# A change to a kernel

A Trainium2 kernel in raw Bass. Each change is traced through the code before it is run; then its result is given, and at the end why.

## The inputs

From the reference program:

~~~python
kernel_name = 'mk_prb_d4_jaxref_r8_2caa55'
~~~

The reference program's inputs, by name, type and shape:

~~~text
L0_attn_x: float32 [1, 2048, 128]
L0_attn_ln_g: float32 [128]
L0_attn_ln_b: float32 [128]
L0_attn_W_in: float32 [128, 512]
L0_attn_conv_w: float32 [256, 4]
L0_attn_conv_b: float32 [256]
L0_attn_W_x: float32 [256, 40]
L0_attn_W_dt: float32 [8, 256]
L0_attn_b_dt: float32 [256]
L0_attn_A_log: float32 [256, 16]
L0_attn_Dskip: float32 [256]
L0_attn_W_out: float32 [256, 128]
L0_ffn_w_gate: float32 [352, 128]
L0_ffn_w_up: float32 [352, 128]
L0_ffn_w_down: float32 [128, 352]
L1_attn_Wq: float32 [128, 128]
L1_attn_bq: float32 [128]
L1_attn_Wk: float32 [128, 128]
L1_attn_bk: float32 [128]
L1_attn_Wv: float32 [128, 128]
L1_attn_bv: float32 [128]
L1_attn_Wa: float32 [128, 1]
L1_attn_ba: float32 [1]
L1_attn_Wb: float32 [128, 1]
L1_attn_bb: float32 [1]
L1_attn_Wg: float32 [128, 128]
L1_attn_bg: float32 [128]
L1_attn_Wo: float32 [128, 128]
L1_attn_bo: float32 [128]
L1_ffn_router_w: float32 [8, 128]
L1_ffn_W1: float32 [8, 128, 512]
L1_ffn_b1: float32 [8, 512]
L1_ffn_W2: float32 [8, 512, 128]
L1_ffn_b2: float32 [8, 128]
L2_attn_Wq: float32 [128, 128]
L2_attn_bq: float32 [128]
L2_attn_Wk: float32 [128, 128]
L2_attn_bk: float32 [128]
L2_attn_Wv: float32 [128, 128]
L2_attn_bv: float32 [128]
L2_ffn_w_gate: int32 [384, 128]
L2_ffn_w_up: int32 [384, 128]
L2_ffn_w_down: int32 [128, 384]
L3_attn_Wq: float32 [128, 128]
L3_attn_bq: float32 [128]
L3_attn_Wk: float32 [128, 128]
L3_attn_bk: float32 [128]
L3_attn_Wv: float32 [128, 128]
L3_attn_bv: float32 [128]
L3_attn_Wo: float32 [128, 128]
L3_attn_bo: float32 [128]
L3_attn_m: float32 [16]
L3_ffn_w_gate: int32 [384, 128]
L3_ffn_w_up: int32 [384, 128]
L3_ffn_w_down: int32 [128, 384]
~~~

## The kernel

This version passes the check below. Parts that the changes do not touch are left out, as marked.

~~~python
import numpy as np
import concourse.bass as bass
from concourse import mybir
from contextlib import ExitStack
F32 = mybir.dt.float32
BF16 = mybir.dt.bfloat16
F32R = mybir.dt.float32r
I32 = mybir.dt.int32
U32 = mybir.dt.uint32
ALU = mybir.AluOpType
ACT = mybir.ActivationFunctionType
AX = mybir.AxisListType
P = 128
T = 2048
TILES = T // P
BLK = 512
NBLK = T // BLK
TPB = BLK // P
# ... lines 19 to 28 left out
    def sb(self, name, shape, dt=F32):
        return self.stack.enter_context(self.nc.sbuf_tensor(f"{self.name}_{name}", shape, dt))
# ... lines 31 to 36 left out
def keep_clock(nc, S, bank, n):
    for _ in range(n):
        nc.tensor.transpose(bank[:, 0:P], S.ident[:, :], S.ident[:, :])
# ... lines 40 to 43 left out
def blk(b):
    return bass.ts(b, BLK)
# ... lines 46 to 49 left out
class FfnWeights:
    def __init__(self, nc, S, W, layers, ph, banks):
        self.nc, self.S, self.W, self.layers, self.banks = nc, S, W, layers, banks
# ... lines 53 to 55 left out
    def sync(self, sp):
        for n, layer in enumerate(self.layers):
            for i, w in enumerate(("w_gate", "w_up")):
                sp.dma_start(self.raw[:, n, i, :, :], self.W[f"L{layer}_ffn_{w}"].rearrange("(f p) d -> p f d", p=P)).then_inc(self.loaded, 16)
            sp.dma_start(self.raw[:, n, 2, :, :], self.W[f"L{layer}_ffn_w_down"].rearrange("p (f d) -> p f d", f=HT)).then_inc(self.loaded, 16)
    def scalar_cast(self, act, n):
        act.wait_ge(self.loaded, 48 * len(self.layers))
        self.nc.scalar.activation(self.wf[:, n // 3, n % 3, :, :], self.raw[:, n // 3, n % 3, :, :], ACT.Copy).then_inc(self.cast, 1)
    def tensor(self, pe, n):
# ... lines 65 to 67 left out
        for f in range(HT):
            last = self.nc.tensor.transpose(self.banks[n % len(self.banks)][:, bass.ts(f, P)], self.wf[:, n // 3, n % 3, f, :], self.S.ident[:, :])
        last.then_inc(self.turned, 1)
    def scalar(self, act, n):
# ... lines 72 to 74 left out
        self.nc.scalar.activation(dst, self.banks[n % len(self.banks)][:, 0:HID], ACT.Copy, scale=1.0 if n % 3 < 2 else QSCALE).then_inc(self.copied, 1)
DI, DS, DC, DR = 256, 16, 4, 8
JT = DI // P
FF0 = 352
FT0 = 3
Q16 = 16
FP4_MAGIC = 1.5 * 2.0 ** 22
# ... lines 82 to 87 stand in the diff
    for i, make in enumerate((
            lambda: nc.vector.tensor_reduce(amax, src, AX.X, ALU.max, apply_absolute_value=True),
            lambda: nc.vector.tensor_scalar(scale, amax, 1.0 / 6.0, 1e-12, ALU.mult, ALU.max),
            lambda: nc.vector.reciprocal(inv, scale),
# ... lines 92 to 96 left out
def fp4_round(nc, pool, tmp, steps, ready, n):
# ... lines 98 to 102 left out
    nc.gpsimd.tensor_tensor(a, a, scale.unsqueeze(2).broadcast_to(list(a.shape)), ALU.mult).then_inc(ready, 1)
def layer0_phases(nc, S, W):
    with Phase(nc, "l0") as big:
        XM = big.sb("XM", [P, DC - 1 + T + 13])
        UC = big.sb("UC", [P, JT, T])
# ... lines 108 to 119 stand in the diff
        negA = big.sb("negA", [P, JT, DS])
        diagD = big.sb("diagD", [P, JT, P])
        wraw = big.sb("wraw", [P, 9 * P])
        wgT = big.sb("wgT", [P, 2, FF0])
        wdT = big.sb("wdT", [P, FT0, P])
# ... lines 125 to 129 left out
        bc_rows = nc.dram_tensor("bc_rows", (2 * DS, T), F32, kind="Internal").ap()
        third = cols[:, 8:9]
        xqT = UC[:, 0, :]
        zeroed, ln_loaded, cw_loaded, win_loaded, proj_loaded, ffn_loaded, rest_loaded = (
            big.sem(n) for n in ("zeroed", "ln_loaded", "cw_loaded", "win_loaded", "proj_loaded", "ffn_loaded", "rest_loaded"))
        RING, CRING, HRING = 5, 3, 4
# ... lines 136 to 138 left out
        KIND = "DPDPTGGTGGTGTGTG" + "TGTGTGTGTTGTGTTG" + 2 * "TGTGTTGTGTGTTGTG"
        LAST = STEPS - 1
        number = lambda n: KIND[:n].count(KIND[n])
        by_pe = [n for n in range(STEPS) if KIND[n] in "TG"]
        turns = lambda n: sum(m < n for m in by_pe)
        BC = DR + DS
        GROUP = [slice(0, TPB), slice(TPB, TILES)]
        with Phase(nc, "l0s") as ph:
            W2, SHIFT = JT * BLK, 16
            HW = BLK + 4 * SHIFT
            PADS = (STEPS - 1) // RING * SHIFT
            SPOT = JT * HW
            HCS = PADS + RING * SPOT
            ring = ph.sb("ring", [P, HCS + CRING * W2])
            pair = lambda at: ring[:, at:at + W2].rearrange("p (j t) -> p j t", j=JT)
            def h(n):
                at = PADS + n % RING * SPOT - n // RING * SHIFT
                return ring[:, at:at + SPOT].rearrange("p (j t) -> p j t", j=JT)[:, :, 0:BLK]
            hc = [pair(HCS + i * W2) for i in range(CRING)]
            c_rest = ph.sb("c_rest", [P, T + 16])
            b_all = ph.sb("b_all", [P, HRING * BLK + 16])
            c_wide = [v[:, 2 + at:2 + at + 2 * BLK].rearrange("p (s t) -> p s t", s=2)
                      for v in (c_rest, S.XF) for at in (0, 2 * BLK)]
            b_wide = [b_all[:, 2 + i * BLK:2 + (i + 1) * BLK] for i in range(HRING)]
            q_of = [pair(PADS), pair(PADS + SPOT)] + [S.OUTF[:, i * W2:(i + 1) * W2].rearrange("p (j t) -> p j t", j=JT) for i in range(2)]
            ln_of = [pair(PADS + 2 * SPOT), hc[1]] + [DTU[:, :, blk(b)] for b in (2, 3)]
# ... lines 165 to 167 left out
            bT = wins[:, :, :].rearrange("p k d -> p (k d)")[:, 0:TILES * BC].rearrange("p (n c) -> p n c", c=BC)
# ... lines 169 to 178 left out
            stats = ph.sb("stats", [P, TILES, 6])
            mv = ph.sb("mv", [P, TILES, 2])
            sd, rstd, v2, sd2, g2, shift2 = (ph.sb(n, [P, TILES]) for n in ("sd", "rstd", "v2", "sd2", "g2", "shift2"))
# ... lines 182 to 187 left out
            (u_done, u_ready, z_done, z_ready, dbc_done, dbc_ready, dt_done, abs_ready, max_ready, ex_ready, q_ready, ln_ready, series, softened,
             dt_ready, dtu_ready, expd, negA_ready, diagD_ready) = (
                ph.sem(n) for n in ("u_done", "u_ready", "z_done", "z_ready", "dbc_done", "dbc_ready", "dt_done", "abs_ready", "max_ready",
                                    "ex_ready", "q_ready", "ln_ready", "series", "softened", "dt_ready", "dtu_ready", "expd", "negA_ready", "diagD_ready"))
            bc_stored = [ph.sem(f"bc_stored{b}") for b in range(NBLK)]
            decay = lambda n, j: S.bank[2 * (n % 2) + j]
            bank_b, bank_t, bank_y = S.bank[4], S.bank[5], S.bank[6:8]
            y_of = lambda k, j: bank_y[k // 2][:, (k % 2 * JT + j) * P:(k % 2 * JT + j + 1) * P]
            b_spread, bu_dve, bu_pool, decay_ready, h_ready, hc_ready, y_added, gated = (
                ph.sem(n) for n in ("b_spread", "bu_dve", "bu_pool", "decay_ready", "h_ready", "hc_ready", "y_added", "gated"))
            gate_turned, gate_kept, rows_turned, rows_kept = (ph.sem(n) for n in ("gate_turned", "gate_kept", "rows_turned", "rows_kept"))
            last_ready, b_turned, b_kept, dtu_turned, dtu_kept, dtu_late, weighted, diag_ready, bu_turned = (
                ph.sem(n) for n in ("last_ready", "b_turned", "b_kept", "dtu_turned", "dtu_kept", "dtu_late", "weighted", "diag_ready", "bu_turned"))
# ... lines 201 to 206 stand in the diff
                @block.sync
# ... lines 208 to 219 stand in the diff
                            if KIND[n] == "P":
                                i = number(n)
                                if i >= HRING:
                                    sp.wait_ge(bu_pool, i - HRING + 1)
                                sp.dma_start(b_wide[i % HRING], bc_rows[n % DS:n % DS + 1, block_of(n)].broadcast_to([P, BLK])).then_inc(b_loaded[i % HRING], 16)
                    col = lambda w, j: W["L0_attn_" + w][j * P:(j + 1) * P].rearrange("(p a) -> p a", a=1)
                    sp.dma_start(cw[0:1, :], W["L0_attn_conv_w"].rearrange("(a d) k -> a (d k)", a=1)).then_inc(cw_loaded, 16)
                    sp.dma_start(win[:, :], W["L0_attn_W_in"]).then_inc(win_loaded, 16)
                    for i, w in enumerate(("ln_g", "ln_b")):
                        sp.dma_start(cols[:, i:i + 1], col(w, 0)).then_inc(ln_loaded, 16)
                    for i, w in enumerate(("conv_b", "b_dt")):
# ... lines 231 to 237 stand in the diff
                        sp.dma_start(wraw[:, 3 * i * P:(3 * i + 2) * P].rearrange("p (f d) -> p f d", f=2),
                                     src[0:2 * P, :].rearrange("(f p) d -> p f d", p=P)).then_inc(ffn_loaded, 16)
                        sp.dma_start(wraw[0:FF0 - 2 * P, (3 * i + 2) * P:(3 * i + 3) * P], src[2 * P:FF0, :]).then_inc(ffn_loaded, 16)
                    sp.dma_start(down, W["L0_ffn_w_down"]).then_inc(ffn_loaded, 16)
# ... lines 242 to 254 left out
                def _(pe):
                    def turn(b):
# ... lines 257 to 259 left out
                        for k in range(TPB):
                            last = nc.tensor.transpose(S.bank[5][:, bass.ts(k, P)], S.TMPT[:, b * TPB + k, :], S.ident[:, :])
# ... lines 262 to 273 left out
                    def gate_in(b):
                        for i in range(2):
                            if b:
                                pe.wait_ge(z_ready, 2 * (b - 1) + i + 1)
                            for k in range(2):
                                at = DC - 1 + b * BLK + (2 * i + k) * P
                                last = nc.tensor.matmul(S.bank[2 + i][:, k * DI:(k + 1) * DI], XM[:, at:at + P], win[:, DI:2 * DI],
                                                        start=True, stop=True)
# ... lines 282 to 299 stand in the diff
                            pe.wait_ge(xm_ready, NBLK)
                        else:
                            pe.wait_ge(w_copied, i)
                        for f in range(FT0):
                            n = min(P, FF0 - f * P)
                            if i < 2:
                                last = nc.tensor.transpose(S.bank[5][:, f * P:f * P + P], wraw[:, (3 * i + f) * P:(3 * i + f + 1) * P], S.ident[:, :])
                            else:
# ... lines 308 to 326 stand in the diff
                        else:
                            pe.wait_ge(dtu_late, b - 1)
                        if i:
                            pe.wait_ge(bu_dve, KIND[:b * DS or DS // 2].count("D"))
# ... lines 331 to 336 left out
                        bank = bank_b if i else bank_t
                        for k in range(2):
                            for j in range(JT):
                                at = b * BLK + (2 * i + k) * P
                                last = nc.tensor.transpose(bank[:, (k * JT + j) * P:(k * JT + j + 1) * P], DTU[:, j, at:at + P], S.ident[:, :])
                        last.then_inc(dtu_turned, 1)
                    def turn_input(n):
                        i = number(n)
                        pe.wait_ge(weighted, i + 1)
                        for j in range(JT):
                            pe.wait_ge(h_ready, JT * (n - 2) + j + 1)
                            for k in range(TPB):
                                last = nc.tensor.transpose(decay(n, j)[:, bass.ts(k, P)], buT[i % 2][:, k, j * P:(j + 1) * P], S.ident[:, :])
                            last.then_inc(bu_turned, 1)
                    def spread_input(n):
                        i = number(n)
# ... lines 353 to 360 left out
                    def add_y(n):
                        if n % DS == 0:
                            if n:
                                pe.wait_ge(gated, n // DS)
                            else:
                                pe.wait_ge(max_ready, JT * NBLK)
                                pe.wait_ge(diagD_ready, 1)
                            for k in range(TPB):
                                for j in range(JT):
                                    at = n // DS * BLK + k * P
                                    nc.tensor.matmul(y_of(k, j), UC[:, j, at:at + P], diagD[:, j, :], start=(k % 2 == 0 and j == 0), stop=False)
# ... lines 372 to 375 left out
                        for k in range(TPB):
                            for j in range(JT):
                                last = nc.tensor.matmul(y_of(k, j), hc[n % CRING][:, j, bass.ts(k, P)], S.ident[:, :],
                                                        start=False, stop=(n % DS == DS - 1 and k % 2 == 1 and j == JT - 1), is_transpose=True)
                        last.then_inc(y_added, 1)
                    def turn_gated(b, i):
# ... lines 382 to 385 left out
                        for k in range(2):
                            for j in range(JT):
                                last = nc.tensor.transpose(bank_t[:, (2 * j + k) * P:(2 * j + k + 1) * P],
# ... lines 389 to 426 left out
                    for n in range(STEPS + 1):
                        if n + 2 < STEPS and KIND[n + 2] == "T":
# ... lines 429 to 436 left out
                        if n and (n < DS or n % DS != 1):
                            if n > DS and n % DS == 2:
                                add_y(n - 2)
                            if n == STEPS - 1:
                                pe.wait_ge(rows_kept, NBLK - 1)
                                keep_clock(nc, S, bank_t, 14)
# ... lines 443 to 448 left out
                    keep_clock(nc, S, bank_t, 9)
                @block.scalar
                def _(act):
                    def deviations(i):
                        rows = GROUP[i]
                        act.wait_ge(moments_ready, i + 1)
                        nc.scalar.activation(sd[:, rows], mv[:, rows, 1], ACT.Sqrt, bias=S.eps[:, 0:1]).then_inc(sd_ready, 1)
                        act.wait_ge(v2_ready, i + 1)
                        nc.scalar.activation(sd2[:, rows], v2[:, rows], ACT.Sqrt, bias=S.eps[:, 0:1]).then_inc(sd2_ready, 1)
# ... lines 458 to 465 left out
                        if b == 0:
                            act.wait_ge(ln_loaded, 32)
                        nc.scalar.activation(XM[:, DC - 1 + b * BLK:DC - 1 + (b + 1) * BLK], S.bank[5][:, :], ACT.Identity,
                                             bias=b_col, scale=g_col).then_inc(xm_ready, 1)
# ... lines 470 to 476 stand in the diff
                            act.wait_ge(z_done, 2 * b + i + 1)
# ... lines 478 to 484 stand in the diff
                            nc.scalar.activation(DTU[:, j, blk(b)], S.bank[6 + j][:, :], ACT.Abs, bias=b_dt[j]).then_inc(abs_ready, 1)
                    def exponent(b):
                        act.wait_ge(abs_ready, JT * (b + 1))
                        nc.scalar.activation(DTU[:, :, blk(b)], DTU[:, :, blk(b)], ACT.Exp, scale=-1.0).then_inc(ex_ready, 1)
                    def square(b):
                        act.wait_ge(ex_ready, b + 1)
                        act.wait_ge(zeroed, 4)
                        nc.scalar.activation(q_of[b], DTU[:, :, blk(b)], ACT.Square, bias=third[:, 0:1], scale=3.0 ** -0.5).then_inc(q_ready, 1)
                    def logarithm(b):
# ... lines 494 to 496 left out
                        nc.scalar.activation(ln_of[b], DTU[:, :, blk(b)], ACT.Ln, bias=S.one_col[:, 0:1]).then_inc(ln_ready, 1)
                    def keep_weight(i):
                        act.wait_ge(w_turned, i + 1)
                        if i < 2:
                            nc.scalar.activation(wgT[:, i, :], S.bank[5][:, 0:FF0], ACT.Copy).then_inc(w_copied, 1)
                        else:
                            nc.scalar.activation(wdT[:, 0:2, :], S.bank[5][:, 0:2 * P].rearrange("p (f d) -> p f d", f=2), ACT.Copy)
                            nc.scalar.activation(wdT[0:96, 2, :], S.bank[5][0:96, 2 * P:3 * P], ACT.Copy).then_inc(w_copied, 1)
                    def forget(n, j):
# ... lines 506 to 508 left out
                                act.wait_ge(h_ready, JT * by_pe[i - 2] + j + 1)
                        elif n >= 2:
                            act.wait_ge(h_ready, JT * (n - 2) + j + 1)
                        if n % DS == 0 and j == 0:
                            act.wait_ge(dt_ready, n // DS + 1)
# ... lines 514 to 520 stand in the diff
                            act.wait_ge(dt_ready, 3)
                        elif b:
                            act.wait_ge(bu_turned, JT * turns((b - 1) * DS))
                        for i in range(2):
                            act.wait_ge(dtu_turned, 2 * b + i + 1)
                            nc.scalar.activation(dtuT[b % 2][:, 2 * i:2 * i + 2, :], (bank_b if i else bank_t)[:, :].rearrange("p (k c) -> p k c", k=2),
                                                 ACT.Copy).then_inc(dtu_kept, 1)
                    def weight(n):
                        i = number(n)
                        if i >= 2:
                            act.wait_ge(bu_turned, JT * (turns([m for m in by_pe if KIND[m] == "T"][i - 2]) + 1))
                        act.wait_ge(b_kept, 1)
                        act.wait_ge(dtu_kept, 2 * (n // DS + 1))
                        for k in range(TPB):
                            last = nc.scalar.activation(buT[i % 2][:, k, :], dtuT[n // DS % 2][:, k, :], ACT.Identity,
                                                        scale=bT[:, n // DS * TPB + k, DR + n % DS:DR + n % DS + 1])
                        last.then_inc(weighted, 1)
                    def keep_gated(b, i):
                        act.wait_ge(gate_turned, 2 * b + i + 1)
                        at = b * BLK + i * 2 * P
                        nc.scalar.activation(DTU[:, :, at:at + 2 * P], bank_t[:, :].rearrange("p (j c) -> p j c", j=JT), ACT.Copy).then_inc(gate_kept, 1)
                    def keep_rows(b):
                        act.wait_ge(rows_turned, b + 1)
                        nc.scalar.activation(xqT[:, blk(b)], bank_t[:, :], ACT.Copy).then_inc(rows_kept, 1)
# ... lines 545 to 571 left out
                    nc.scalar.activation(negA[:, :, :], alog[:, :, :], ACT.Copy, scale=-1.0).then_inc(negA_ready, 1)
# ... lines 573 to 617 left out
                def _(pool):
                    def keep_norm(b):
                        pool.wait_ge(normed, b + 1)
                        pool.wait_ge(normed2, b + 1)
                        rows = slice(b * TPB, (b + 1) * TPB)
# ... lines 623 to 626 left out
                    def scaled_u(b):
                        pool.wait_ge(dt_ready, b + 1)
                        nc.gpsimd.tensor_tensor(DTU[:, :, blk(b)], DT[:, :, blk(b)], UC[:, :, blk(b)], ALU.mult).then_inc(dtu_ready, 1)
                    def input_of(n):
# ... lines 631 to 640 left out
                        nc.gpsimd.tensor_tensor(h(n)[:, :, :], DTU[:, :, block_of(n)], wide(b_wide[i % HRING]), ALU.mult).then_inc(bu_pool, 1)
# ... lines 642 to 650 left out
                    def diagonal(n):
# ... lines 652 to 657 left out
                        row = bT[:, n // DS * TPB:(n // DS + 1) * TPB, DR + n % DS:DR + n % DS + 1]
# ... lines 659 to 672 left out
                    nc.gpsimd.tensor_tensor(w3, wa, tw[1].unsqueeze(2).broadcast_to(list(wa.shape)), ALU.mult).then_inc(wq_ready, 1)
# ... lines 674 to 691 left out
                def _(dve):
# ... lines 693 to 704 left out
                    def second_variance(i):
                        rows = GROUP[i]
                        dve.wait_ge(sd_ready, i + 1)
                        nc.vector.reciprocal(rstd[:, rows], sd[:, rows]).then_inc(norm_steps, 1)
                        dve.wait_ge(norm_steps, 4 * i + 1)
                        nc.vector.tensor_tensor(v2[:, rows], mv[:, rows, 1], rstd[:, rows], ALU.mult).then_inc(norm_steps, 1)
                        dve.wait_ge(norm_steps, 4 * i + 2)
                        nc.vector.tensor_tensor(v2[:, rows], v2[:, rows], rstd[:, rows], ALU.mult).then_inc(v2_ready, 1)
                    def second_gain(i):
                        rows = GROUP[i]
                        dve.wait_ge(sd2_ready, i + 1)
                        nc.vector.reciprocal(g2[:, rows], sd2[:, rows]).then_inc(norm_steps, 1)
                        dve.wait_ge(norm_steps, 4 * i + 3)
                        nc.vector.tensor_tensor(g2[:, rows], g2[:, rows], rstd[:, rows], ALU.mult).then_inc(norm_steps, 1)
                        dve.wait_ge(norm_steps, 4 * i + 4)
                        nc.vector.scalar_tensor_tensor(shift2[:, rows], mv[:, rows, 0], -1.0, g2[:, rows], ALU.mult, ALU.mult).then_inc(gains_ready, 1)
# ... lines 721 to 731 left out
                    def positive(b):
                        for j in range(JT):
                            dve.wait_ge(abs_ready, JT * b + j + 1)
                            nc.vector.tensor_scalar(DT[:, j, blk(b)], S.bank[6 + j][:, :], b_dt[j], 0.0, ALU.add, ALU.max).then_inc(max_ready, 1)
                    def power_series(b):
                        dve.wait_ge(q_ready, b + 1)
                        nc.vector.scalar_tensor_tensor(q_of[b], q_of[b], 13.0 / 16.0, DTU[:, :, blk(b)], ALU.add, ALU.mult).then_inc(series, 1)
# ... lines 739 to 742 left out
                    def add_soft(b):
                        dve.wait_ge(softened, b + 1)
                        dve.wait_ge(max_ready, JT * (b + 1))
                        nc.vector.tensor_tensor(DT[:, :, blk(b)], DT[:, :, blk(b)], q_of[b], ALU.add).then_inc(dt_ready, 1)
                    def scaled_u(b):
# ... lines 748 to 754 stand in the diff
                            dve.wait_ge(dtu_late, n // DS - 1)
                        if n >= RING:
                            dve.wait_ge(hc_ready, n - RING + 1)
                        nc.vector.tensor_tensor(h(n)[:, :, :], DTU[:, :, block_of(n)], wide(bank_b[:, :]), ALU.mult).then_inc(bu_dve, 1)
                    def scan(n, j):
                        i = number(n)
# ... lines 761 to 811 left out
                    for j in range(JT):
                        last = nc.vector.tensor_scalar(diagD[:, j, :], S.ident[:, :], dskip[j], None, ALU.mult)
# ... lines 814 to 845 left out
        with Phase(nc, "l0f") as ph:
            UT = 2
            NU, UW, SETS = TILES // UT, UT * P, 3
# ... lines 849 to 872 left out
            with ph.block() as block:
# ... lines 874 to 877 left out
                def _(dve):
# ... lines 879 to 884 left out
                    def scales(u):
# ... lines 886 to 899 left out
                        for k in range(UT):
                            t = u * UT + k
                            nc.vector.scalar_tensor_tensor(ha[i][:, k, :, :], blocks(up_bank(t)[:, 0:FF0]), FP4_NUDGE,
                                                           inv[i][:, k, :].unsqueeze(2).broadcast_to([P, NQ, Q16]), ALU.mult, ALU.mult).then_inc(a_ready, 1)
# ... lines 904 to 914 left out
                def _(pool):
                    for u in range(NU):
# ... lines 917 to 923 left out
                        nc.gpsimd.tensor_tensor(a, a, scale[i][:, :, :].unsqueeze(3).broadcast_to([P, UT, NQ, Q16]), ALU.mult).then_inc(hq_ready, 1)
                @block.tensor
                def _(pe):
# ... lines 927 to 937 left out
                    def turn(u):
# ... lines 939 to 944 left out
                        for f in range(FT0):
# ... lines 946 to 949 left out
                            for k in range(UT):
                                at = f % 2 * UW + k * P
# ... lines 952 to 984 left out
                def _(act):
# ... lines 986 to 995 left out
                    def store(u):
                        act.wait_ge(out_done, u + 1)
                        nc.scalar.activation(S.OUTF[:, unit(u)], out_cols, ACT.Copy).then_inc(out_ready, 1)
                    def keep(u):
# ... lines 1000 to 1003 left out
                        nc.scalar.activation(hqT[u % 2][0:FF0 - 2 * P, 2, :], bank_co[0:FF0 - 2 * P, 0:UW], ACT.Copy).then_inc(hqT_ready, 1)
                    def keep_last():
                        for i in range(2):
                            act.wait_ge(last_turned, i + 1)
                            at = (NBLK - 1) * BLK + i * 2 * P
                            nc.scalar.activation(DTU[:, :, at:at + 2 * P], (bank_co if i else bank_ab)[:, :].rearrange("p (j c) -> p j c", j=JT),
                                                 ACT.Copy).then_inc(last_kept, 1)
# ... lines 1011 to 1034 left out
NE, FFE = 8, 512
FE = FFE // P
CAP = -(-T * 5 // (NE * 4))
# ... lines 1038 to 1065 left out
def layer1_phases(nc, S, W):
    with Phase(nc, "l1") as big:
# ... lines 1068 to 1070 left out
        row = lambda w: w.rearrange("(a p) -> a p", a=1)
        with Phase(nc, "l1at") as att:
# ... lines 1073 to 1088 left out
            with Phase(nc, "l1m") as ph:
                flat = lambda a: a.rearrange("p k d -> p (k d)")
                wall = E.wall[:, :, :, :].rearrange("p e i f -> p (e i f)")
                at = 0
# ... lines 1093 to 1124 left out
                number, first = (ph.sb(n, [P, CH, NE]) for n in ("number", "first"))
                ohb = ph.sb("ohb", [P, CH, NE], BF16)
                LEAST = 2.0 ** -60
                before = ph.sb("before", [P, P])
                zero = ExpertZero(nc, S, E, ph, hid, S.bank[4:6], S.bank[6])
                bank_b, bank_g, bank_gt, bank_pt, bank_r = (S.bank[i] for i in (7, 2, 3, 5, 7))
# ... lines 1131 to 1138 left out
                (b_turned, b_ready, ab_ready, ey_ready, squared, summed, ln_ready, lss_ready, la_steps, la_ready, rn_ready, beta_ready, g_done, g_ready,
                 dif_ready, g_turned, gT_ready, e_ready, bg_ready, k_ready, kb_ready, kd_ready, v_ready, kbg_ready) = (
                    ph.sem(n) for n in ("b_turned", "b_ready", "ab_ready", "ey_ready", "squared", "summed", "ln_ready", "lss_ready", "la_steps", "la_ready",
# ... lines 1142 to 1159 left out
                with ph.block() as block:
                    @block.sync
                    def _(sp):
# ... lines 1163 to 1167 left out
                        for n, c, width in cols:
                            sp.dma_start(brow[0:1, c:c + width], row(W["L1_attn_b" + n])).then_inc(brow_loaded, 16)
# ... lines 1170 to 1175 left out
                        sp.dma_start(E.b2[:, :, :], W["L1_ffn_b2"].unsqueeze(0).broadcast_to([P, NE, P])).then_inc(E.zero_loaded, 16)
                        sp.dma_start(KD[:, 0, :], row(W["L1_attn_bo"]).broadcast_to([P, P])).then_inc(E.zero_loaded, 16)
                        for h in range(HEADS):
                            sp.dma_start(S.mwide[h * HD:(h + 1) * HD, 0:1], row(W["L3_attn_m"])[:, h:h + 1].broadcast_to([HD, 1])).then_inc(m_loaded, 16)
# ... lines 1180 to 1205 left out
                    def _(pool):
# ... lines 1207 to 1244 left out
                        nc.gpsimd.tensor_tensor(E.b2[:, :, :], E.b2[:, :, :], KD[:, 0:1, :].broadcast_to([P, NE, P]), ALU.add).then_inc(E.b2_ready, 1)
                        pool.wait_ge(E.b2_ready, 1)
                        def unit_keys(q):
                            rows = quads(q)
                            nc.gpsimd.tensor_tensor(K[:, rows, :], K[:, rows, :], rn[:, rows].unsqueeze(2).broadcast_to([P, TPB, P]), ALU.mult).then_inc(k_ready, 1)
                        def weighted_keys(q):
                            rows = quads(q)
# ... lines 1252 to 1254 left out
                            nc.gpsimd.tensor_tensor(kb[q % 2].rearrange("p (k d) -> p k d", k=TPB), K[:, rows, :],
                                                    beta[:, rows].unsqueeze(2).broadcast_to([P, TPB, P]), ALU.mult).then_inc(kb_ready, 1)
# ... lines 1257 to 1289 left out
                    def _(pe):
# ... lines 1291 to 1335 left out
                        nc.tensor.transpose(S.bank[7][:, 0:NE], rw, S.ident[0:NE, 0:NE]).then_inc(rw_turned, 1)
# ... lines 1337 to 1354 left out
                        nc.tensor.transpose(bank_b[:, 0:NE * FE], brows, S.ident[0:NE * FE, 0:NE * FE]).then_inc(b_turned, 1)
# ... lines 1356 to 1378 left out
                        nc.tensor.transpose(bank_pt[0:CH, 0:P], prob[:, :], S.ident[:, :]).then_inc(prob_turned, 1)
# ... lines 1380 to 1408 left out
                        nc.tensor.transpose(bank_gt[0:CH, 0:P], g[:, :], S.ident[:, :]).then_inc(g_turned, 1)
# ... lines 1410 to 1457 left out
                    def _(act):
                        def decay(q):
# ... lines 1460 to 1462 left out
                            nc.scalar.activation(KT[q % 2], S.bank[0][:, :], ACT.Copy).then_inc(kt_ready, 1)
                            nc.scalar.activation(KBT[q % 2], S.bank[1][:, :], ACT.Copy).then_inc(kt_ready, 1)
# ... lines 1465 to 1469 left out
                            nc.scalar.activation(EG[:, blk(q)], S.bank[2][:, :], ACT.Exp).then_inc(egr_ready, 1)
# ... lines 1471 to 1476 left out
                        def copy_x(b):
                            act.wait_ge(x_turned, b + 1)
                            nc.scalar.activation(xcols(b), S.bank[4 + b % 2][:, :], ACT.Copy).then_inc(xf_ready, 1)
# ... lines 1480 to 1488 left out
                        def sigmoid(b):
                            act.wait_ge(gate_done, b + 1)
                            nc.scalar.activation(GT[:, blk(b)], S.bank[6 + b % 2][:, :], ACT.Sigmoid, bias=bqg[:, 1:2]).then_inc(gate_ready, 1)
                        def keep_prob(b):
                            act.wait_ge(pr_done, b + 1)
                            nc.scalar.activation(prow[:, blk(b)], S.bank[4 + b % 2][:, :], ACT.Copy).then_inc(prow_ready, 1)
# ... lines 1495 to 1502 left out
                        nc.scalar.activation(probT[0:CH, :], bank_pt[0:CH, 0:P], ACT.Copy).then_inc(probT_ready, 1)
# ... lines 1504 to 1514 left out
                        for b in range(NBLK):
                            act.wait_ge(q_done, b + 1)
                            nc.scalar.activation(QT[:, blk(b)], S.bank[b][:, :], ACT.Identity, bias=bqg[:, 0:1]).then_inc(q_ready, 1)
# ... lines 1518 to 1531 left out
                        nc.scalar.activation(S.fade[:, :], S.msig[:, :], ACT.Exp, scale=-float(np.log(T))).then_inc(fade_ready, 1)
# ... lines 1533 to 1539 left out
                        nc.scalar.activation(gT[0:CH, :], bank_gt[0:CH, 0:P], ACT.Copy).then_inc(gT_ready, 1)
                        nc.scalar.activation(kdf[:, :], dif[:, :], ACT.Exp).then_inc(e_ready, 1)
                        for j in range(CH):
                            if j < NBLK:
                                decay(j)
                            elif j < 2 * NBLK:
# ... lines 1546 to 1548 left out
                                for t in range((j - NBLK) * TPB, (j - NBLK + 1) * TPB):
                                    nc.scalar.activation(KD[:, t, :], K[:, t, :], ACT.Copy, scale=kdf[:, t:t + 1]).then_inc(kd_ready, 1)
                            if 3 <= j < 15:
                                zero.scalar_up(act, j + 1)
                            if 8 <= j < 12:
                                act.wait_ge(beta_ready, 1)
                                for t in range((j - 8) * TPB, (j - 7) * TPB):
                                    nc.scalar.activation(V[:, t, :], V[:, t, :], ACT.Copy, scale=beta[:, t:t + 1]).then_inc(v_ready, 1)
# ... lines 1557 to 1561 left out
                        for l in range(LEVELS):
                            for q in range(NBLK):
                                act.wait_ge(y_done, l * NBLK + q + 1)
                                nc.scalar.activation(flat(Y[:, q, :, :]), S.bank[2 * q][:, :], ACT.Copy).then_inc(y_ready, 1)
                        for q in range(NBLK):
                            act.wait_ge(w_done, q + 1)
                            nc.scalar.activation(flat(NWT[:, quads(q), :]), S.bank[2 * q + 1][:, :], ACT.Copy, scale=-1.0).then_inc(w_ready, 1)
                    @block.vector
                    def _(dve):
# ... lines 1571 to 1676 left out
                        dve.wait_ge(b_turned, 1)
                        nc.vector.tensor_copy(E.b1[:, :], bank_b[:, 0:NE * FE]).then_inc(b_ready, 1)
# ... lines 1679 to 1745 left out
            with Phase(nc, "l1s") as ph:
# ... lines 1747 to 1769 left out
                at = 0
# ... lines 1771 to 1821 left out
                out_bank, bank_t, bank_kv = S.bank[3], S.bank[4:6], S.bank[6]
                weights = lambda b: S.ffn[2 + b // NBLK]
                rows = lambda b: slice(b % NBLK * TPB, (b % NBLK + 1) * TPB)
                tokens = lambda b: range(b % NBLK * TPB, (b % NBLK + 1) * TPB)
                xcols = lambda b: S.XF[:, S.XPAD + b % NBLK * BLK:S.XPAD + (b % NBLK + 1) * BLK]
                with ph.block() as block:
                    @block.sync
                    def _(sp):
# ... lines 1830 to 1834 left out
                        for e in range(1, NE):
                            sp.wait_ge(ys_ready, 2 * e)
                            at = (e - 1) * CAP
                            sp.dma_start(E.gy[at:at + (CT - 1) * P, :].rearrange("(n p) d -> p n d", p=P), ys[:, e - 1, 0:CT - 1, :]).then_inc(E.stored, 16)
                            sp.dma_start(E.gy[at + (CT - 1) * P:at + CAP, :], ys[0:tiles[-1][1], e - 1, CT - 1, :]).then_inc(E.stored, 16)
                        for i, n in enumerate("qkv"):
                            sp.dma_start(wqkv3[:, i, :], W["L3_attn_W" + n]).then_inc(late_loaded, 16)
                            sp.dma_start(bwide[:, bass.ts(i, P)], row(W["L3_attn_b" + n]).broadcast_to([P, P])).then_inc(late_loaded, 16)
                        sp.dma_start(wo3[:, :], W["L3_attn_Wo"]).then_inc(late_loaded, 16)
                        sp.dma_start(bow[:, :], row(W["L3_attn_bo"]).broadcast_to([P, P])).then_inc(late_loaded, 16)
                        for b in range(NBLK):
                            sp.wait_ge(finished, b + 1)
                            sp.dma_start(S.out[:, rows(b), :], S.X[:, rows(b), :]).then_inc(written, 16)
                        sp.wait_ge(written, 16 * NBLK)
                    @block.gpsimd
                    def _(pool):
# ... lines 1851 to 1854 left out
                        def add_rows(b):
                            pool.wait_ge(gathered[b], 16 * TPB)
                            nc.gpsimd.tensor_tensor(S.X[:, rows(b), :], S.X[:, rows(b), :], S.XNT[:, rows(b), :], ALU.add).then_inc(row_added, 1)
# ... lines 1858 to 1863 left out
                        def root(b):
                            pool.wait_ge(moments_ready, b + 1)
                            nc.gpsimd.tensor_scalar(var[:, rows(b)], mv[:, rows(b), 1], LN_EPS, None, ALU.add).then_inc(root_steps, 1)
                            pool.wait_ge(root_steps, b + 1)
                            nc.gpsimd.tensor_tensor(rstd[:, rows(b)], var[:, rows(b)], power[:, :], ALU.pow).then_inc(rstd_ready, 1)
                        def shifts(b):
                            nc.gpsimd.tensor_scalar(less[:, rows(b)], mv[:, rows(b), 0], -1.0, None, ALU.mult).then_inc(shift_steps, 1)
# ... lines 1871 to 2614 left out
class ExpertZero:
    def __init__(self, nc, S, E, ph, hid, up_bank, out_bank):
        self.nc, self.S, self.E, self.hid, self.up_bank, self.out_bank = nc, S, E, hid, up_bank, out_bank
        self.h_done, self.h_ready, self.y_done, self.y_ready = (ph.sem(n) for n in ("zh_done", "zh_ready", "zy_done", "zy_ready"))
    def tensor_up(self, pe, j):
        b, f = divmod(j, FE)
        at = self.S.XPAD + b * BLK
# ... lines 2622 to 2650 left out
    S = Shared()
    Phase.semaphores = []
    with Phase(nc, "all") as ph:
        S.bank = [ph.stack.enter_context(nc.psum_tensor(f"bank{i}", [P, 512], F32)) for i in range(8)]
        S.XPAD = 2
        S.chained = CHAINED
        S.X = ph.sb("X", [P, TILES, P])
        S.XNT = ph.sb("XNT", [P, TILES, P])
        S.TMPT = ph.sb("TMPT", [P, TILES, P])
        S.XF = ph.sb("XF", [P, T + 2 * S.XPAD])
        S.OUTF = ph.sb("OUTF", [P, T])
        S.ident = ph.sb("ident", [P, P])
        S.ones = ph.sb("ones", [P, P])
        S.eps = ph.sb("eps", [P, 1])
        S.one_col = S.ones
        S.ffn = {layer: (ph.sb(f"wguT{layer}", [P, 2, HID], F32R), ph.sb(f"wdT{layer}", [P, HT, P])) for layer in FFN_LAYERS}
        S.slot = ph.sb("slot", [P, TILES], U32)
        S.mask = ph.sb("mask", [P, 3, P], BF16)
        S.mwide, S.msig, S.fade = (ph.sb(n, [P, 1]) for n in ("mwide", "msig", "fade"))
        S.out = out.rearrange("a (n p) d -> p (a n) d", p=P)
        S.gy = nc.dram_tensor("gy", (SLOTS + T, P), F32, kind="Internal").ap()
        S.x_loaded = [ph.sem(f"x_loaded{b}") for b in range(NBLK)]
# ... lines 2673 to 2698 left out
    arrays, W = {}, {}
# ... lines 2700 to 2702 left out
        W[name] = nc.dram_tensor(f"in_{name}", a.shape, mybir.dt.from_np(a.dtype), kind="ExternalInput").ap()
# ... lines 2704 to 2707 left out
~~~

## The check

Each version is built for the chip and then run in the instruction-level simulator with its race detector on. The run must end, and the outputs must be finite and agree with the reference within bounds. A version can fail by a data race, a semaphore race, a deadlock, NaN or inf, wrong values, a read of memory that it has not written, or a refusal by the build. The simulator fills memory that was never written with NaN and refuses most reads of bytes that still belong to an earlier tile.

## Change 1, to the kernel above

~~~diff
--- before.py
+++ after.py
@@ -82,6 +82,7 @@
 FP4_NUDGE = 1.0 - 2.0 ** -22
 FP4_SPACING = 2.0 ** 22 - 1.0
 DT_SMALL = 1.2e-7
+HALF, HBLK = P // 2, BLK // 2
 def fp4_scale(nc, dve, src, tmp, steps, ready, n):
     amax, scale, inv, a, c = tmp
     wide = lambda v: v.unsqueeze(2).broadcast_to(list(src.shape))
@@ -108,12 +109,12 @@
         ZT = big.sb("ZT", [P, TILES * DI])
         DT = big.sb("DT", [P, JT, T])
         DTU = big.sb("DTU", [P, JT, T])
-        DBC = big.sb("DBC", [DR + 2 * DS, T])
+        DBC = big.sb("DBC", [2 * HALF + DR + 2 * DS - HALF, T // 2])
         win = big.sb("win", [P, 2 * DI])
         wins = big.sb("wins", [P, DC, DI])
         cw = big.sb("cw", [1, DI * DC])
         wx = big.sb("wx", [P, JT, DR + 2 * DS])
-        wdt = big.sb("wdt", [DR, DI])
+        wdt = big.sb("wdt", [HALF + DR, DI])
         wout = big.sb("wout", [P, JT, P])
         cols = big.sb("cols", [P, 16])
         alog = big.sb("alog", [P, JT, DS])
@@ -201,6 +202,8 @@
             b_loaded = [ph.sem(f"b_loaded{i}") for i in range(HRING)]
             c_loaded = [ph.sem(f"c_loaded{i}") for i in range(HRING)]
             block_of = lambda n: blk(n // DS)
+            half = lambda b, g: slice(b * BLK + g * HBLK, b * BLK + (g + 1) * HBLK)
+            dbc = lambda g, rows, b: DBC[g * HALF:g * HALF + rows, bass.ts(b, HBLK)]
             zy = lambda b, i: ZT[:, (JT * b + i) * BLK:(JT * b + i + 1) * BLK]
             wide = lambda c: c.unsqueeze(1).broadcast_to([P, JT, BLK])
             with ph.block() as block:
@@ -208,12 +211,13 @@
                 def _(sp):
                     def store(b):
                         sp.wait_ge(dbc_ready, b + 1)
-                        sp.dma_start(bc_rows[:, blk(b)], DBC[DR:DR + 2 * DS, blk(b)]).then_inc(bc_stored[b], 16)
+                        for g in range(2):
+                            sp.dma_start(bc_rows[:, half(b, g)], DBC[g * HALF + DR:g * HALF + DR + 2 * DS, bass.ts(b, HBLK)]).then_inc(bc_stored[b], 16)
                     def fetch(p):
                         if p >= HRING:
                             sp.wait_ge(hc_ready, 2 * (p - HRING) + 2)
                         if 2 * p % DS == 0:
-                            sp.wait_ge(bc_stored[2 * p // DS], 16)
+                            sp.wait_ge(bc_stored[2 * p // DS], 32)
                         s, at = DS + 2 * p % DS, p % HRING
                         sp.dma_start(c_wide[at], bc_rows[s:s + 2, block_of(2 * p)].unsqueeze(0).broadcast_to([P, 2, BLK])).then_inc(c_loaded[at], 16)
                         for n in (2 * p, 2 * p + 1):
@@ -231,7 +235,8 @@
                         for j in range(JT):
                             sp.dma_start(cols[:, 2 + 2 * i + j:3 + 2 * i + j], col(w, j)).then_inc(proj_loaded, 16)
                     sp.dma_start(wx[:, :, :], W["L0_attn_W_x"].rearrange("(j p) c -> p j c", p=P)).then_inc(proj_loaded, 16)
-                    sp.dma_start(wdt[:, :], W["L0_attn_W_dt"]).then_inc(proj_loaded, 16)
+                    for g in range(2):
+                        sp.dma_start(wdt[g * HALF:g * HALF + DR, :], W["L0_attn_W_dt"]).then_inc(proj_loaded, 16)
                     sp.wait_ge(zeroed, 2)
                     for i, w in enumerate(("w_gate", "w_up")):
                         src = W["L0_ffn_" + w]
@@ -282,18 +287,22 @@
                             last.then_inc(z_done, 1)
                     def project(b):
                         pe.wait_ge(u_ready, JT * (b + 1))
-                        pe.wait_ge(proj_loaded, 96)
+                        pe.wait_ge(proj_loaded, 112)
                         if b:
                             pe.wait_ge(dbc_ready, b)
                         for j in range(JT):
-                            last = nc.tensor.matmul(S.bank[4][0:DR + 2 * DS, :], wx[:, j, :], UC[:, j, blk(b)], start=(j == 0), stop=(j == JT - 1))
+                            for g in range(2):
+                                last = nc.tensor.matmul(S.bank[4][g * HALF:g * HALF + DR + 2 * DS, 0:HBLK], wx[:, j, :], UC[:, j, half(b, g)],
+                                                        start=(j == 0), stop=(j == JT - 1))
                         last.then_inc(dbc_done, 1)
                     def step_size(b):
                         pe.wait_ge(dbc_ready, b + 1)
-                        for j in range(JT):
-                            if b:
-                                pe.wait_ge(max_ready, JT * (b - 1) + j + 1)
-                            nc.tensor.matmul(S.bank[6 + j][:, :], wdt[:, j * P:(j + 1) * P], DBC[0:DR, blk(b)], start=True, stop=True).then_inc(dt_done, 1)
+                        if b:
+                            pe.wait_ge(max_ready, JT * b)
+                        for j, g in ((0, 0), (1, 1), (0, 1), (1, 0)):
+                            last = nc.tensor.matmul(S.bank[6 + j][:, g * HBLK:(g + 1) * HBLK], wdt[g * HALF:g * HALF + DR, j * P:(j + 1) * P], dbc(g, DR, b),
+                                                    start=True, stop=True)
+                        last.then_inc(dt_done, JT)
                     def turn_weight(i):
                         pe.wait_ge(wq_ready, 1)
                         if i == 0:
@@ -308,19 +317,30 @@
                                 last = nc.tensor.transpose(S.bank[5][0:n, f * P:(f + 1) * P], down[:, f * P:f * P + n], S.ident[:, :])
                         last.then_inc(w_turned, 1)
                     def spread(n):
-                        row = S.ident[0:DR + 2 * DS, DR + n % DS:DR + n % DS + 1].broadcast_to([DR + 2 * DS, P])
                         if n == 0:
                             pe.wait_ge(dbc_ready, NBLK)
                         else:
                             pe.wait_ge(bu_dve, number(n))
                         if n >= DS:
                             pe.wait_ge(dtu_kept, 2 * (n // DS + 1))
-                        nc.tensor.matmul(bank_b[:, :], row, DBC[:, block_of(n)], start=True, stop=True).then_inc(b_spread, 1)
+                        for g in range(2):
+                            if g:
+                                pe.wait_ge(b_spread, 2 * number(n) + 1)
+                            at = g * HALF
+                            row = S.ident[at:at + DR + 2 * DS, at + DR + n % DS:at + DR + n % DS + 1].broadcast_to([DR + 2 * DS, P])
+                            nc.tensor.matmul(bank_b[:, g * HBLK:(g + 1) * HBLK], row, dbc(g, DR + 2 * DS, n // DS), start=True, stop=True).then_inc(b_spread, 1)
                     def turn_b():
                         pe.wait_ge(w_copied, 3)
-                        for t in range(TILES):
-                            last = nc.tensor.transpose(bank_t[:, t * BC:(t + 1) * BC], DBC[0:BC, bass.ts(t, P)], S.ident[0:BC, 0:BC])
-                        last.then_inc(b_turned, 1)
+                        for g in range(2):
+                            if g:
+                                pe.wait_ge(b_turned, 1)
+                            at = g * HALF
+                            for b in range(NBLK):
+                                for k in range(2):
+                                    t = b * TPB + 2 * g + k
+                                    last = nc.tensor.transpose(bank_t[:, t * BC:(t + 1) * BC], DBC[at:at + BC, b * HBLK + k * P:b * HBLK + (k + 1) * P],
+                                                               S.ident[at:at + BC, at:at + BC])
+                            last.then_inc(b_turned, 1)
                     def turn_dtu(b, i):
                         if b < 2:
                             pe.wait_ge(dtu_ready, b + 1)
@@ -470,7 +490,7 @@
                     def silu_u(b, j):
                         act.wait_ge(u_done, JT * b + j + 1)
                         if b == 0 and j == 0:
-                            act.wait_ge(proj_loaded, 96)
+                            act.wait_ge(proj_loaded, 112)
                         nc.scalar.activation(UC[:, j, blk(b)], S.bank[j][:, :], ACT.Silu, bias=conv_b[j]).then_inc(u_ready, 1)
                     def silu_z(b):
                         for i in range(2):
@@ -478,7 +498,9 @@
                             nc.scalar.activation(zy(b, i), S.bank[2 + i][:, :], ACT.Silu).then_inc(z_ready, 1)
                     def keep_dbc(b):
                         act.wait_ge(dbc_done, b + 1)
-                        nc.scalar.activation(DBC[:, blk(b)], S.bank[4][0:DR + 2 * DS, :], ACT.Copy).then_inc(dbc_ready, 1)
+                        for g in range(2):
+                            last = nc.scalar.activation(dbc(g, DR + 2 * DS, b), S.bank[4][g * HALF:g * HALF + DR + 2 * DS, 0:HBLK], ACT.Copy)
+                        last.then_inc(dbc_ready, 1)
                     def magnitude(b):
                         for j in range(JT):
                             act.wait_ge(dt_done, JT * b + j + 1)
@@ -514,7 +536,7 @@
                         dst = kept[turns(n) % 2][:, j, :] if KIND[n] in "TG" else decay(n, j)[:, :]
                         nc.scalar.activation(dst, DT[:, j, block_of(n)], ACT.Exp, scale=negA[:, j, n % DS:n % DS + 1]).then_inc(decay_ready, 1)
                     def keep_b():
-                        act.wait_ge(b_turned, 1)
+                        act.wait_ge(b_turned, 2)
                         nc.scalar.activation(bT, bank_t[:, 0:TILES * BC].rearrange("p (n c) -> p n c", c=BC), ACT.Copy).then_inc(b_kept, 1)
                     def keep_dtu(b):
                         if b == 1:
@@ -748,7 +770,7 @@
                         dve.wait_ge(dt_ready, b + 1)
                         nc.vector.tensor_tensor(DTU[:, :, blk(b)], DT[:, :, blk(b)], UC[:, :, blk(b)], ALU.mult).then_inc(dtu_late, 1)
                     def input_of(n):
-                        dve.wait_ge(b_spread, number(n) + 1)
+                        dve.wait_ge(b_spread, 2 * number(n) + 2)
                         if n // DS < 2:
                             dve.wait_ge(dtu_ready, n // DS + 1)
                         else:
~~~

### Trace

1. Hunks, in order.
 - Constants: HALF = 64, HBLK = 256.
 - DBC goes from [36, 2048] to [100, 1024]; wdt from [4, 256] to [68, 256].
 - New lambdas `half` (token columns) and `dbc` (partition half g, block b).
 - `store`: two DMAs per block; the `bc_stored` wait goes from 16 to 32.
 - wdt is loaded twice; `proj_loaded` waits go from 96 to 112 (PE, ACT).
 - `project`: bank 4 at partitions 0-35 and 64-99, columns 0-255.
 - `step_size`: four matmuls into banks 6 and 7; one increment of `dt_done` by 2.
 - `spread`: two matmuls into bank 4; `b_spread` rises by 2 per call, and DVE waits `2 * number(n) + 2`.
 - `turn_b`: two halves into bank 5; `b_turned` reaches 2, and `keep_b` waits for 2.
 - `keep_dbc`: two activations, one increment.

2. Layout. Token b*512 + g*256 + c now sits at partition g*64 + row, column b*256 + c. DBC height is 2*64+36-64 = 100, so the g = 1 rows 64..99 fit exactly. Block 3 columns are 768..1023 of 1024. Partitions 36..63 are never written; each printed read covers 0:36 or 64:100 or a part of them. DBC shrinks from 8192 to 4096 bytes per partition and wdt stays at 1024, so space falls.

3. `proj_loaded`. conv_b and b_dt over two j give 4 DMAs, wx gives 1, wdt now gives 2: 7 × 16 = 112. The old total was 6 × 16 = 96. Both printed waits ask for 112, the full total, so neither can be satisfied before every one of the seven transfers lands. wdt rows 0:4 and 64:68 are both written from the same source before any read.

4. `store`. For b = 0, g = 1, source DBC[68:100, 0:256] is 32 × 256, and destination bc_rows[:, 256:512] is 32 × 256. For b = 3, g = 1 the destination is 1792:2048. Two DMAs add 32 to `bc_stored[b]`, and `fetch` waits 32, the whole sum, before its c_wide read and the P reads of that block. A partial count from mixed engines cannot meet it.

5. `project`. For each j the same wx columns multiply UC halves. Outputs of 36 partitions at 0 and 64 cover quadrants 0-1 and 2-3. Could the second `start=True` destroy the first group's open sum in bank 4? The order is (j0,g0 start), (j0,g1 start), (j1,g0), (j1,g1). The Trainium skill's PSUM page makes the clear per bank × written quadrants, so groups in different quadrants are independent. They are different column tiles over the same rows, and those may share a bank on disjoint partitions. The increment sits on the last matmul; matmuls complete in program order, so g = 0 is done as well. `pe.wait_ge(dbc_ready, b)` protects the bank from the previous copy.

6. `keep_dbc`. Reads bank 4 at 0:36 and 64:100, columns 0:256, all written by step 5, to the same partitions of DBC. Only the second activation signals. ScalarE is a strict FIFO, and its two writes are consecutive; `keep_weight` has the same form on wdT. Is a completion of the second earlier than the first conceivable? Both are 256 elements long with no differing operands, and the queue is in order, so `dbc_ready` covers both.

7. `step_size` operands. Stationary wdt[g*64 : g*64+4, 128 columns] and moving dbc(g, 4, b) start on the same partition, 0 or 64, both legal row positions. Output is 128 partitions, columns g*256..g*256+255, so bank 6+j receives all 512 tokens in order. Each is a single matmul; the second `start=True` on a bank clears bits, not data, so the first half survives.

8. `step_size` waits. For b = 1 `max_ready` ≥ 2: DVE has read both banks of block 0, and `positive` itself waited for `abs_ready`, so ACT has read them too. For b = 3 it is ≥ 6. This is no weaker than the removed per-j wait 2*(b-1)+j+1. `dt_done` jumps 0→2, 2→4, ..., 8; ACT's waits 2b+j+1 are met only by the jump of block b, after all four matmuls. The skill gives compute semaphores as stepping by 1, yet `then_inc` takes an amount and no printed rule refuses 2; some risk remains.

9. Do different row tiles write one bank at once here? Order: (bank 6, row 0), (bank 7, row 64), (bank 6, row 64), (bank 7, row 0). The first two may overlap, on different banks. The third uses row 64, still occupied by the second, and so streams behind it; the first started before the second with equal length. The fourth starts after the third, hence after the second's stream. The tensor page says matmuls start and end in program order. So the two same-bank pairs are separated by a matmul on the later one's row tile or by its start. No semaphore stands between them, so a stricter detector could object. Pipeline tails are the thin part; the order itself closes the streaming overlap.

10. `spread`. For n = 0: wait `dbc_ready` 4, matmul g = 0, wait `b_spread` ≥ 1, matmul g = 1, value 2; DVE waits 2. For n = 2, number 1: `bu_dve` ≥ 1, then wait 3, then value 4; DVE waits 4. KIND holds only those two D steps. Row tiles 0 and 64 on bank 4 are separated by the semaphore. The selector ident[64:100, column 68 + n%16] has its one at row 4 + n%16 within the half, matching DBC row 68 + n%16.

11. `turn_b`. For g = 0, b = 0 gives t = 0, 1; for g = 1, t = 2, 3; the end is b = 3, g = 1, t = 14, 15. All 16 groups of 20 columns (0..319) are written, which is what `keep_b` reads. For t = 14 the source columns are 768..895 at partitions 64:84, i.e. tokens 1792..1919: correct. The identity block ident[64:84, 64:84] is diagonal. The halves are separated by `b_turned` ≥ 1, and ACT waits 2.

12. Deadlock: each new PE wait (`b_spread`, `b_turned`) is on an earlier instruction of the same queue that needs nothing later. `max_ready` for the whole of block b-1 needs that block's `dt_done`, through `abs_ready`. No cycle appears. Left-out lines could hold other users of these names; nothing is concluded from them.

13. Weighing. Mapping, counts and waits agree throughout. The riskiest new access is the pair of unsynchronised row tiles in banks 6 and 7, closed by `for j, g in ((0, 0), (1, 1), (0, 1), (1, 0))`; next is the increment of 2. The forecast is that the version passes.

Verdict before the run: it passes the check (chance of passing: 70 in 100).

### Result

The version failed with a data race.

~~~text
PsumBankConflict: PSUM bank conflict (core 0): PE WRITE(bank6) and the earlier PE WRITE(bank6) both use PSUM bank 6, partitions 0-31, and nothing orders them: the earlier instruction is PE instruction #35 and engine PE is only synchronized with PE instructions through #26. PSUM collision: two Tensor Engine matmuls from different row tiles (stationary operands at SBUF partitions 0 and 64, tiling mode 32x128) write the same PSUM bank quadrant (partitions 0-127 and 0-127) without ordering. The PE array runs different row tiles of one tiling mode concurrently; on trn2 this is NRT error 1004 (PSUM_COLLISION) at 4 or more fp32 columns per matmul and silently wrong sums at 1-2 columns.
Prior Instruction I-236 :  PE Matmult wait:S[l0s_dbc_ready]>=1 out=[dt.float32@bank6_set:[[512, 128], [1, 256]]] in=[dt.float32@l0_DBC_set:[[1024, 8], [1, 256]], dt.float32@l0_wdt_set:[[256, 8], [1, 128]]] start_tensor_calc=True stop_tensor_calc=True tile_size=(32, 128) tile_position=(0, 0) 
Current Instruction I-238 :  PE Matmult out=[dt.float32@bank6_set+256:[[512, 128], [1, 256]]] in=[dt.float32@l0_DBC_set+65536:[[1024, 8], [1, 256]], dt.float32@l0_wdt_set+16384:[[256, 8], [1, 128]]] start_tensor_calc=True stop_tensor_calc=True tile_size=(32, 128) tile_position=(64, 0) 
~~~

## Trying a fix

Two PE matmuls of `step_size` write bank 6: I-236 from row tile 0 and I-238 from row tile 64. The message calls the earlier one PE instruction #35 and finds PE synchronized only through #26. They are the pairs (0, 0) and (0, 1) of the added loop over `j, g`. Step 9 saw that no semaphore stands between them but took queue order as enough, which it is not across row tiles. Pairs (1, 1) and (1, 0) repeat the slip in bank 7. A repair can make PE wait for the first pair before the second; `spread` and `turn_b` already wait so. With `dt_done` then rising in two steps, `magnitude` must wait for both: at `JT * b + 1` half of bank 6 is missing.

~~~diff
--- before.py
+++ after.py
@@ -300,8 +300,12 @@
                         if b:
                             pe.wait_ge(max_ready, JT * b)
-                        for j, g in ((0, 0), (1, 1), (0, 1), (1, 0)):
-                            last = nc.tensor.matmul(S.bank[6 + j][:, g * HBLK:(g + 1) * HBLK], wdt[g * HALF:g * HALF + DR, j * P:(j + 1) * P], dbc(g, DR, b),
-                                                    start=True, stop=True)
-                        last.then_inc(dt_done, JT)
+                        for i in range(2):
+                            if i:
+                                pe.wait_ge(dt_done, JT * b + 1)
+                            for j in range(JT):
+                                g = (i + j) % 2
+                                last = nc.tensor.matmul(S.bank[6 + j][:, g * HBLK:(g + 1) * HBLK], wdt[g * HALF:g * HALF + DR, j * P:(j + 1) * P], dbc(g, DR, b),
+                                                        start=True, stop=True)
+                            last.then_inc(dt_done, 1)
                     def turn_weight(i):
                         pe.wait_ge(wq_ready, 1)
@@ -504,5 +508,5 @@
                     def magnitude(b):
                         for j in range(JT):
-                            act.wait_ge(dt_done, JT * b + j + 1)
+                            act.wait_ge(dt_done, JT * (b + 1))
                             nc.scalar.activation(DTU[:, j, blk(b)], S.bank[6 + j][:, :], ACT.Abs, bias=b_dt[j]).then_inc(abs_ready, 1)
                     def exponent(b):
~~~

The wait at `JT * b + 1` puts the first pair's completion before the second pair in both banks; (1, 1) completes after (0, 0), so one increment covers both. The second increment follows the wait, and `dt_done` still ends each block at `JT * (b + 1)`, where ACT now waits. `max_ready` orders consecutive blocks. What remains is a detector that doubts completion across row tiles, a left-out waiter on `dt_done`, or a later fault that the first one hid. Chance of passing: 80 in 100.

The patched version passed the check.

The run bears out that one wait between the two pairs, with `magnitude` raised to `JT * (b + 1)`, cures the fault; the patched version was not run on a chip. The split by halves stays, and so does the freedom to overlap inside a pair. Given up is any overlap of the second pair with the first. The `magnitude` hunk was not tested alone. No other printed place needs the same mend.

## Why change 1 failed

The Trainium skill's PSUM page gives the rule: different row tiles may not access one bank at the same time, and software has to order them. Disjoint columns do not help, because the conflict is per bank and quadrant.

Before the change each bank got one matmul per block, all with `wdt` at partition 0, and the `max_ready` wait guarded its reuse.

A chip is exposed: the skill reports error 1004 for such writes, measured at 4 or more columns, and these have 256. This exact interleaving was not run on a chip.

The trace in hindsight. Step 9 found the right place and closed it wrongly, and step 13 repeats that when it calls the access closed. It took "matmuls start and end in program order" and "streams behind it" to mean that two writes cannot overlap. The Trainium skill's tensor page shows different row tiles running together, starting about 4 ns apart, with ordered starts and ends all the same. Ordered ends let one increment cover a pair, as in the patched version, but they do not keep two writes apart. The same diff guards the same pattern with waits, as steps 10 and 11 record.

The trace also misread `DI, DS, DC, DR = 256, 16, 4, 8` as DR = 4. The height is 104, the halves have 40 rows, wdt has 72, and BC is 24, so `keep_b` reads 384 columns. The message's `[1024, 8]` agrees. The layout conclusions survive.

Step 8's doubt about an increment of 2 is not what the message reports. The patched version increments `dt_done` by 1 twice per block.

To carry over. When matmuls of one tiling mode take their stationary operands from different row tiles, check that their writes to one PSUM bank quadrant are separated by a wait that implies the earlier one's completion or by an explicit drain. Interleaving other banks between them or relying on queue order is not enough.
